# A change to a kernel

A Trainium2 kernel in raw Bass. Each change is traced through the code before it is run; then its result is given, and at the end why.

## The inputs

The reference program's inputs, by name, type and shape:

~~~text
x: float32 [8, 2048, 128]
adj: int32 [2048, 2048]
L0_gnn_W: float32 [128, 128]
L0_gnn_a: float32 [256, 1]
L0_gnn_node_weights: float32 [2048]
L0_gnn_node_bias: float32 [2048]
L0_gnn_ln_gamma: float32 [128]
L0_gnn_ln_beta: float32 [128]
L1_gnn_W_q: float32 [128, 128]
L1_gnn_W_k: float32 [128, 128]
L1_gnn_W_v: float32 [128, 128]
L1_gnn_W_o: float32 [128, 128]
L1_gnn_b_o: float32 [128]
L2_gnn_W_self: float32 [128, 128]
L2_gnn_b_self: float32 [128]
L2_gnn_W_neigh: float32 [128, 128]
L2_gnn_b_neigh: float32 [128]
L3_gnn_W: float32 [128, 128]
L3_gnn_a: float32 [256, 1]
~~~

## The kernel

This version passes the check below. Parts that the changes do not touch are left out, as marked.

~~~python
from contextlib import ExitStack
import concourse.bass as bass
from concourse import mybir
ALU = mybir.AluOpType
ACT = mybir.ActivationFunctionType
AX = mybir.AxisListType
F32 = mybir.dt.float32
F16 = mybir.dt.float16
BF16 = mybir.dt.bfloat16
I32 = mybir.dt.int32
P = 128
B = 8
N = 2048
F = 128
T = N // P
HEADS = 4
HD = F // HEADS
# ... lines 18 to 23 left out
class Scope:
# ... lines 25 to 31 left out
    def sem(self, name):
        sem = self.nc.alloc_semaphore(name=f"{self.name}_{name}")
# ... lines 34 to 45 left out
def norm_stats(nc, dve, st, tmp, done, base):
# ... lines 47 to 51 left out
    nc.vector.scalar_tensor_tensor(out=diff, in0=diff, scalar=0.25, in1=diff,
                                   op0=ALU.mult, op1=ALU.mult).then_inc(done, 1)
    dve.wait_ge(done, base + 3)
    nc.vector.tensor_scalar(ssq, ssq, 1.0 / F, LN_EPS, ALU.mult, ALU.add).then_inc(done, 1)
    dve.wait_ge(done, base + 5)
    nc.vector.tensor_tensor(var, ssq, diff, ALU.add).then_inc(done, 1)
def norm_shift(nc, dve, tmp, rstd, shift, done, rooted, roots):
    dve.wait_ge(rooted, roots)
    nc.vector.scalar_tensor_tensor(out=shift, in0=tmp[:, 0, :], scalar=-0.5, in1=rstd,
                                   op0=ALU.mult, op1=ALU.mult).then_inc(done, 1)
# ... lines 62 to 65 left out
def masks_and_nodes0(nc, io, keep):
    E = F + 2
    THREES = [range(t, min(t + 3, T)) for t in range(0, T, 3)]
    TH = len(THREES)
    with ExitStack() as stack:
# ... lines 71 to 77 left out
        h0 = [s.sb(f"h0{k}", [P, T, E]) for k in range(2)]
        h1 = s.sb("h1", [P, T, F])
        h = s.sb("h", [P, T, F + 1])
        w_in, w_mean, w = s.sb("w_in", [P, F]), s.sb("w_mean", [P, 1]), s.sb("w", [P, E])
        gamma = s.sb("gamma", [P, F])
# ... lines 83 to 99 left out
        scale = s.sb("scale", [P, T, P])
# ... lines 101 to 103 left out
        rstd_h = s.sb("rstd_h", [P, T])
# ... lines 105 to 109 left out
        weights_in, consts_ready, ident_ready = s.sem("weights_in"), s.sem("consts_ready"), s.sem("ident_ready")
# ... lines 111 to 116 left out
        counted = s.sem("counted")
        prepared, w_ready = s.sem("prepared"), s.sem("w_ready")
        chain_x, rooted_x, chain_h, rooted_h = s.sem("chain_x"), s.sem("rooted_x"), s.sem("chain_h"), s.sem("rooted_h")
        x_normed, h_turned, hT_kept = s.sem("x_normed"), s.sem("h_turned"), s.sem("hT_kept")
        projected, h0_kept, h1_ready = s.sem("projected"), s.sem("h0_kept"), s.sem("h1_ready")
        gamma_done, h_ready, h_stored = s.sem("gamma_done"), s.sem("h_ready"), s.sem("h_stored")
        own_done, scores_kept = s.sem("own_done"), s.sem("scores_kept")
        block = s.block()
        CHAIN = NORM_STEPS + 1
        CHAIN_H = 5
        def batches(eng, turn):
            turn(0, 0, 0)
            with eng.Fori(0, B // 2 - 2) as i:
                turn(2 * i + 1, 1, i)
                turn(2 * i + 2, 0, i + 1)
            for b in range(B - 3, B):
                turn(b, b % 2, b // 2)
        def last(b):
            return isinstance(b, int) and b == B - 1
        def first(b):
            return isinstance(b, int) and b == 0
        def late(b):
            return isinstance(b, int) and b >= B - 2
        @block.sync
        def _(sp):
            def load_x(b, k):
                sp.dma_start(flat(x[k][:]), node_tiles(io["x"], b)).then_inc(x_loaded[k], 16)
            def load_adj(b, k):
                rows = io["adj"].rearrange("(p t) j -> p t j", t=T)[:, bass.ds(2 * b + k, 1), :]
                sp.dma_start(adj_in[:, k, :], rows.rearrange("p one j -> p (one j)")).then_inc(adj_loaded[k], 16)
            def store_mbias(b, k):
                sp.wait_ge(mbias_ready, 2 * b + k + 1)
                sp.dma_start(io["mask_bias"][bass.ds((2 * b + k) * P, P), :], mbias[:, k, :]).then_inc(mbias_stored[k], 16)
            def store_h(b):
                sp.wait_ge(h_ready, b + 1)
                sp.dma_start(io["h_nodes"][bass.ds(b, 1)].rearrange("one p t f -> p (one t f)"), flat(h[:])).then_inc(h_stored, 16)
            def load_masks(b):
                for a in range(2):
                    sp.wait_ge(m01_ready, 2 * (b - 1) + a + 1)
                    load_adj(b, a)
                    store_mbias(b - 1, a)
            def turn(b, k, half):
                if not isinstance(b, int) or b < B - 3:
                    sp.wait_ge(x_normed, CH * (b + 2))
                    load_x(b + 3, 1 - k)
                if not late(b):
                    load_masks(b + 2)
                if not first(b):
                    store_h(b - 1)
            load_x(0, 0)
            sp.dma_start(nw[:], io["L0_gnn_node_weights"][:]).then_inc(weights_in, 16)
            sp.dma_start(nb[:], io["L0_gnn_node_bias"][:]).then_inc(weights_in, 16)
            load_adj(0, 0)
            sp.dma_start(w_in[:], io["L0_gnn_W"][:]).then_inc(weights_in, 16)
            load_x(1, 1)
            load_adj(0, 1)
            sp.dma_start(gamma[:], io["L0_gnn_ln_gamma"][0:1, :].partition_broadcast(P)).then_inc(weights_in, 16)
            sp.dma_start(beta[:], io["L0_gnn_ln_beta"][0:1, :].partition_broadcast(P)).then_inc(weights_in, 16)
            for k in range(2):
                sp.dma_start(a12[:, k, :], io["L0_gnn_a"][k:k + 1, :].partition_broadcast(P)).then_inc(weights_in, 16)
            load_masks(1)
            sp.wait_ge(x_normed, CH)
            load_x(2, 0)
            turn(0, 0, 0)
            with sp.Fori(0, B // 2 - 2) as i:
                turn(2 * i + 1, 1, i)
                turn(2 * i + 2, 0, i + 1)
            for b in range(B - 3, B):
                turn(b, b % 2, b // 2)
            for a in range(2):
                store_mbias(B - 1, a)
            store_h(B - 1)
            for k in range(2):
                sp.wait_ge(mbias_stored[k], 16 * B)
            sp.wait_ge(h_stored, 16 * B)
        @block.gpsimd
        def _(pool):
            def root_x(b):
                pool.wait_ge(x_normed, CH * b)
                norm_root(nc, pool, tmp_x, minus_half[:], rstd_x[:], chain_x, b * CHAIN + NORM_STEPS, rooted_x)
# ... lines 197 to 207 stand in the diff
            nc.gpsimd.memset(h[:, :, F:F + 1], 1.0).then_inc(consts_ready, 1)
            nc.gpsimd.memset(ones[:], 1.0).then_inc(consts_ready, 1)
            nc.gpsimd.memset(nb_parts[:], 0.0).then_inc(consts_ready, 1)
            pool.wait_ge(consts_ready, 6)
            for m in (keep["ident"], keep["ident16"]):
                nc.gpsimd.affine_select(out=m[:], in_=m[:], compare_op=ALU.not_equal, fill=1.0, base=0,
# ... lines 214 to 221 stand in the diff
                dve.wait_ge(adj_loaded[k], 16 * (b + 1))
                dve.wait_ge(mt_turned, 2 * b + k + 1)
                nc.vector.tensor_scalar(m01[:, k, :].rearrange("p (t q) -> p t q", q=P),
                                        adj_in[:, k, :].rearrange("p (q t) -> p t q", t=T), 0, None, ALU.is_gt).then_inc(m01_ready, 1)
                dve.wait_ge(m01_ready, 2 * b + k + 1)
                dve.wait_ge(mbias_stored[k], 16 * b)
                nc.vector.tensor_scalar(mbias[:, k, :], m01[:, k, :], MASKED, -MASKED,
                                        ALU.mult, ALU.add).then_inc(mbias_ready, 1)
            def stats_x(b, k, half):
                dve.wait_ge(x_loaded[k], 16 * (half + 1))
                for t in range(T):
                    ins = nc.vector.bn_stats(st_x[:, t, :], x[k][:, t, :])
                ins.then_inc(chain_x, 1)
                dve.wait_ge(chain_x, b * CHAIN + 1)
                norm_stats(nc, dve, st_x, tmp_x, chain_x, b * CHAIN + 1)
            def shift_of_x(b):
                norm_shift(nc, dve, tmp_x, rstd_x[:], shift_x[:], chain_x, rooted_x, b + 1)
            def stats_h(b, k):
                base = b * CHAIN_H
                square, ssq, var = tmp_h[:, 0, :], tmp_h[:, 1, :], tmp_h[:, 3, :]
                dve.wait_ge(h0_kept, TH * (b + 1) + 2)
                for t in range(T):
                    ins = nc.vector.bn_stats(st_h[:, t, :], h0[k][:, t, 0:F])
                ins.then_inc(chain_h, 1)
                dve.wait_ge(chain_h, base + 1)
                nc.vector.tensor_tensor(square, st_h[:, :, 1], st_h[:, :, 1], ALU.mult).then_inc(chain_h, 1)
                nc.vector.tensor_tensor(ssq, st_h[:, :, 2], st_h[:, :, 5], ALU.add).then_inc(chain_h, 1)
                dve.wait_ge(chain_h, base + 3)
                nc.vector.tensor_scalar(ssq, ssq, 1.0 / F, LN_EPS, ALU.mult, ALU.add).then_inc(chain_h, 1)
                dve.wait_ge(chain_h, base + 4)
                dve.wait_ge(rooted_h, b)
                nc.vector.tensor_tensor(var, ssq, square, ALU.add).then_inc(chain_h, 1)
            def scores(b, k):
                dve.wait_ge(rooted_h, b + 1)
                nc.vector.tensor_tensor(own[:], h0[k][:, :, F], rstd_h[:], ALU.mult).then_inc(own_done, 1)
                nc.vector.tensor_tensor(keep["s2"][:, bass.ds(b, 1), :].rearrange("p one t -> p (one t)"), h0[k][:, :, F + 1], rstd_h[:],
                                        ALU.mult).then_inc(scores_kept, 1)
                dve.wait_ge(own_done, b + 1)
                nc.vector.tensor_scalar(keep["s1"][:, bass.ds(b, 1), :].rearrange("p one t -> p (one t)"), own[:], ba_sum[:, 0:1], None,
# ... lines 261 to 268 stand in the diff
                dve.wait_ge(weights_in, 16 * 7)
                nc.vector.tensor_reduce(w_mean[:], w_in[:], AX.X, ALU.add).then_inc(prepared, 1)
                nc.vector.tensor_tensor(ga[:], a12[:], gamma[:].unsqueeze(1).to_broadcast([P, 2, F]), ALU.mult).then_inc(prepared, 1)
                for k in range(2):
                    nc.vector.tensor_tensor_reduce(out=products[:, k, :], in0=a12[:, k, :], in1=beta[:], scale=1.0, scalar=0.0,
                                                   op0=ALU.mult, op1=ALU.add, accum_out=ba[:, k:k + 1]).then_inc(prepared, 1)
                dve.wait_ge(prepared, 4)
                nc.vector.tensor_scalar(w_mean[:], w_mean[:], 1.0 / F, None, ALU.mult).then_inc(prepared, 1)
                nc.vector.tensor_tensor(ba_sum[:], ba[:, 0:1], ba[:, 1:2], ALU.add).then_inc(prepared, 1)
                dve.wait_ge(prepared, 6)
                nc.vector.tensor_scalar(w[:, 0:F], w_in[:], w_mean[:, 0:1], None, ALU.subtract).then_inc(w_ready, 1)
                dve.wait_ge(w_ready, 1)
                for k in range(2):
                    nc.vector.tensor_tensor_reduce(out=products[:, k, :], in0=w[:, 0:F], in1=ga[:, k, :], scale=1.0, scalar=0.0,
                                                   op0=ALU.mult, op1=ALU.add, accum_out=w[:, F + k:F + k + 1]).then_inc(w_ready, 1)
                dve.wait_ge(nb_turned, 1)
                nc.vector.tensor_copy(nb_rows[:], tp_ps[0:96, 0, 0:P]).then_inc(nb_kept, 1)
                dve.wait_ge(nb_kept, 1)
                nc.vector.tensor_tensor(nb_spread[:], nb_rows[:].unsqueeze(1).to_broadcast([96, T, P]),
                                        tile_of[:].unsqueeze(2).to_broadcast([96, T, P]), ALU.mult).then_inc(nb_ready, 1)
            def split_nb():
                dve.wait_ge(weights_in, 16 * 7)
                dve.wait_ge(consts_ready, 6)
                dve.wait_ge(ident_ready, 2)
                nc.vector.tensor_copy(nb_part[:, 0, :], nb[:]).then_inc(nb_split, 1)
                nc.vector.tensor_tensor(tile_of[:], keep["ident"][0:96, 0:T], keep["ident"][0:96, 32:32 + T], ALU.add).then_inc(nb_split, 1)
                dve.wait_ge(nb_split, 2)
                nc.vector.tensor_tensor(nb_left[:], nb[:], nb_part[:, 0, :], ALU.subtract).then_inc(nb_split, 1)
                nc.vector.tensor_tensor(tile_of[:], tile_of[:], keep["ident"][0:96, 64:64 + T], ALU.add).then_inc(nb_split, 1)
                nc.vector.tensor_copy(nb_parts[:, 0, 0:T], nb_part[:, 0, :]).then_inc(nb_split, 1)
                dve.wait_ge(nb_split, 5)
                nc.vector.tensor_copy(nb_part[:, 1, :], nb_left[:]).then_inc(nb_split, 1)
                dve.wait_ge(nb_split, 6)
                nc.vector.tensor_copy(nb_parts[:, 1, 0:T], nb_part[:, 1, :]).then_inc(nb_split, 1)
                nc.vector.tensor_tensor(nb_parts[:, 2, 0:T], nb_left[:], nb_part[:, 1, :], ALU.subtract).then_inc(nb_split, 1)
            def turn(b, k, half):
                if not first(b):
                    stats_h(b - 1, 1 - k)
                if not last(b):
                    mask(b + 1, 0)
                if not late(b):
                    stats_x(b + 2, k, half + 1)
                if not last(b):
                    mask(b + 1, 1)
                if not first(b):
                    scores(b - 1, 1 - k)
                if not late(b):
                    shift_of_x(b + 2)
                if not first(b):
                    affine(b - 1)
            stats_x(0, 0, 0)
            mask(0, 0)
            shift_of_x(0)
            stats_x(1, 1, 0)
            split_nb()
            mask(0, 1)
            prepare()
            shift_of_x(1)
            batches(dve, turn)
            stats_h(B - 1, 1)
            scores(B - 1, 1)
            affine(B - 1)
            dve.wait_ge(counted, 1)
            nc.vector.tensor_scalar(keep["has_deg"][:], pj_ps[:, 0, 0:T], 0.0, None, ALU.is_gt)
            nc.vector.tensor_scalar(deg[:], pj_ps[:, 0, 0:T], 1.0, None, ALU.max).then_inc(counted, 1)
            dve.wait_ge(counted, 2)
            nc.vector.reciprocal(keep["rdeg"][:], deg[:])
        @block.scalar
        def _(act):
            def keep_mask(b, k):
                act.wait_ge(mt_turned, 2 * b + k + 3)
                nc.scalar.activation(keep["mask_t"][:, :, bass.ds((2 * b + k) * P, P)], mt_ps[:, k], ACT.Copy).then_inc(mt_kept, 1)
            def norm_x(b, k, q):
                if q == 0:
                    act.wait_ge(chain_x, (b + 1) * CHAIN)
                for t in range(4 * q, 4 * q + 4):
                    ins = nc.scalar.activation(hn[k][:, t, :], x[k][:, t, :], ACT.Relu, bias=shift_x[:, t:t + 1],
                                               scale=rstd_x[:, t:t + 1])
                ins.then_inc(x_normed, 1)
            def keep_hT(b, q):
                act.wait_ge(h_turned, CH * b + q + 1)
                nc.scalar.copy(hT[:, q * BANK:(q + 1) * BANK], tp_ps[:, q % 2, :]).then_inc(hT_kept, 1)
            def keep_h0(b, k, n):
                tiles = THREES[n]
# ... lines 353 to 364 stand in the diff
                        norm_x(b + 1, 1 - k, q)
                if not first(b):
                    act.wait_ge(scores_kept, 2 * (b - 1))
                keep_hT(b, 0)
                keep_hT(b, 1)
                ahead(0)
                keep_h0(b, k, 0)
                keep_h0(b, k, 1)
                keep_hT(b, 2)
                ahead(1)
                keep_h0(b, k, 2)
                keep_hT(b, 3)
                ahead(2)
                keep_h0(b, k, 3)
                keep_mask(b, 0)
                keep_h0(b, k, 4)
# ... lines 381 to 388 stand in the diff
            act.wait_ge(weights_in, 16 * 7)
            nc.scalar.activation(nw1[:], nw[:], ACT.Identity, bias=1.0).then_inc(nw1_ready, 1)
            act.wait_ge(nw1_ready, 1)
            act.wait_ge(ident_ready, 2)
            for t in range(T):
                ins = nc.scalar.activation(scale[:, t, :], keep["ident"][:], ACT.Copy, scale=nw1[:, t:t + 1])
            ins.then_inc(scale_ready, 1)
# ... lines 396 to 402 stand in the diff
                pe.wait_ge(m01_ready, 2 * b + k + 1)
                pe.wait_ge(mt_kept, 2 * b + k + 1)
                for t in range(T):
                    mm = nc.tensor.transpose(mt_ps[:, k, t, :], m01[:, k, t * P:(t + 1) * P], keep["ident16"][:])
                mm.then_inc(mt_turned, 1)
            def turn_nodes(b, k, q):
                pe.wait_ge(x_normed, CH * b + q + 1)
                pe.wait_ge(hT_kept, CH * b + q + 1)
                nc.tensor.matmul(tp_ps[:, q % 2, :], ones[0:96, :], nb_spread[:, 4 * q:4 * q + 4, :].rearrange("k t p -> k (t p)"),
                                 start=True, stop=False, skip_group_check=True)
                for t in range(4 * q, 4 * q + 4):
                    mm = nc.tensor.matmul(tp_ps[:, q % 2, (t % 4) * P:(t % 4 + 1) * P], hn[k][:, t, :], scale[:, t, :],
                                          start=False, stop=True, skip_group_check=True)
                mm.then_inc(h_turned, 1)
            def project(b, n):
                pe.wait_ge(hT_kept, CH * b + THREES[n][-1] // 4 + 3)
                pe.wait_ge(h0_kept, TH * b + n + 1)
                for k, t in enumerate(THREES[n]):
                    mm = nc.tensor.matmul(pj_ps[:, n % 2, k * E:(k + 1) * E], hT[:, t * P:(t + 1) * P], w[:], start=True, stop=True)
                mm.then_inc(projected, 1)
            def turn(b, k, half):
                turn_nodes(b, k, 0)
                turn_nodes(b, k, 1)
                project(b, 0)
                project(b, 1)
                turn_nodes(b, k, 2)
                project(b, 2)
                turn_nodes(b, k, 3)
                project(b, 3)
                project(b, 4)
                project(b, 5)
                if not last(b):
                    turn_mask(b + 1, 0)
                    turn_mask(b + 1, 1)
            pe.sem_inc(mt_turned, 2)
            pe.wait_ge(ident_ready, 2)
            pe.wait_ge(weights_in, 16 * 7)
            pe.wait_ge(nb_split, 8)
            nc.tensor.transpose(tp_ps[0:96, 0, 0:P], nb_parts[:].rearrange("p k t -> p (k t)"), keep["ident"][:]).then_inc(nb_turned, 1)
            turn_mask(0, 0)
            turn_mask(0, 1)
            pe.wait_ge(consts_ready, 6)
            pe.wait_ge(scale_ready, 1)
            pe.wait_ge(w_ready, 3)
            pe.wait_ge(nb_ready, 1)
            batches(pe, turn)
            pe.wait_ge(mt_kept, 2 * B + 2)
            pe.wait_ge(h0_kept, TH * B + 2)
            for it in range(T):
                for jt in range(T):
                    mm = nc.tensor.matmul(pj_ps[:, 0, it:it + 1], keep["mask_t"][:, jt, it * P:(it + 1) * P], ones[:, 0:1],
                                          start=(jt == 0), stop=(jt == T - 1))
            mm.then_inc(counted, 1)
def row_shifts(nc, io, keep, name, first):
    CENTRE, HEAD = 0.65, 0.35
    with ExitStack() as stack:
        s = Scope(nc, stack, name)
        ext = s.sb("ext", [P, 2 * B])
        ext_col = s.sb("ext_col", [2 * B, 1])
        ext_diag = s.sb("ext_diag", [2 * B, 2 * B])
        ones = s.sb("ones", [2 * B, P])
        ext_all = s.sb("ext_all", [P, 2 * B])
        span = s.sb("span", [P, B])
        low, high = s.sb("low", [P, B]), s.sb("high", [P, B])
        own = s.sb("own", [P, B, T])
        other = s.sb("other", [P, B, T])
        own_e, other_e, value_e = s.sb("own_e", [P, B, T]), s.sb("other_e", [P, B, T]), s.sb("value_e", [P, B, T])
        factor = s.sb("factor", [P, B, T])
        rows = s.sb("rows", [P, P])
        ext_ps = s.ps("ext_ps", [2 * B, P])
        all_ps = s.ps("all_ps", [P, 2 * B])
        rows_ps = s.ps("rows_ps", [P, P])
        ones_ready, ext_done, ext_turned, diag_done, spread = (s.sem("ones_ready"), s.sem("ext_done"), s.sem("ext_turned"),
                                                               s.sem("diag_done"), s.sem("spread"))
        span_done, exponents, factors = s.sem("span_done"), s.sem("exponents"), s.sem("factors")
        rows_turned, rows_kept, rows_stored = s.sem("rows_turned"), s.sem("rows_kept"), s.sem("rows_stored")
        block = s.block()
        s1, s2 = keep["s1"], keep["s2"]
        by_batch = [P, B, T]
        @block.gpsimd
# ... lines 483 to 485 left out
        def _(dve):
# ... lines 487 to 491 left out
            nc.vector.tensor_scalar(ext_diag[:], keep["ident"][0:2 * B, 0:2 * B], ext_col[:, 0:1], None, ALU.mult).then_inc(diag_done, 1)
# ... lines 493 to 495 left out
            top = ext_all[:, 0:B].unsqueeze(2).to_broadcast(by_batch)
# ... lines 497 to 500 left out
            nc.vector.tensor_scalar(low[:], span[:], -CENTRE, None, ALU.mult).then_inc(span_done, 1)
            nc.vector.tensor_scalar(high[:], span[:], HEAD, None, ALU.mult).then_inc(span_done, 1)
            nc.vector.scalar_tensor_tensor(out=own[:], in0=own[:], scalar=0.0, in1=span[:].unsqueeze(2).to_broadcast(by_batch),
                                           op0=ALU.max, op1=ALU.min).then_inc(span_done, 1)
            dve.wait_ge(span_done, 7)
            nc.vector.scalar_tensor_tensor(out=own_e[:], in0=own[:], scalar=1.0 - SLOPE, in1=low[:].unsqueeze(2).to_broadcast(by_batch),
                                           op0=ALU.mult, op1=ALU.add).then_inc(exponents, 1)
            nc.vector.scalar_tensor_tensor(out=other_e[:], in0=other[:], scalar=SLOPE - 1.0,
                                           in1=low[:].unsqueeze(2).to_broadcast(by_batch), op0=ALU.mult, op1=ALU.add).then_inc(exponents, 1)
            nc.vector.tensor_tensor(value_e[:], other[:], high[:].unsqueeze(2).to_broadcast(by_batch), ALU.add).then_inc(exponents, 1)
# ... lines 511 to 534 left out
def gat_attention(nc, io, keep, name, x_in, x_out, residual_elu):
# ... lines 536 to 541 left out
    with ExitStack() as stack:
# ... lines 543 to 594 left out
        def _(dve):
            def stored_before(half, stores):
                dve.wait_ge(o_stored[1 - half], 16 * stores)
            def finish(k, half, n, stores, loads):
# ... lines 599 to 607 left out
                for it in range(IT):
                    add = h[:, k, half * IT + it, 0:F] if residual_elu else x[:, k, half * IT + it, :]
                    last = nc.vector.scalar_tensor_tensor(out=(y if residual_elu else o)[:, it, :], in0=tile(half, it)[:, 0:F],
                                                          scalar=rz[:, it:it + 1], in1=add, op0=ALU.mult, op1=ALU.add)
# ... lines 612 to 630 left out
            with dve.Fori(0, B // 2) as i:
                for g in range(STEPS):
# ... lines 633 to 638 left out
                    nc.vector.scalar_tensor_tensor(out=w[:, g % PB, :], in0=row[:, k, cols], scalar=keep["s2_08"][:, bass.ds(b, 1), jt],
                                                   in1=keep["mask_t"][:, jt, cols], op0=ALU.max, op1=ALU.mult).then_inc(w_ready, 1)
# ... lines 641 to 651 left out
        def _(act):
            def scale_h(b, k, loads):
                act.wait_ge(h_loaded[k], 16 * loads)
                nc.scalar.copy(value[:, k:k + 1, :], keep["s2_02"][:, bass.ds(b, 1), :]).then_inc(value_kept, 1)
                act.wait_ge(value_kept, b + 1)
                for t in range(T):
                    last = nc.scalar.activation(hv[:, k, t, :], h[:, k, t, :], ACT.Copy, scale=value[:, k, t:t + 1])
                last.then_inc(h_scaled, 1)
            def exp_y(n):
# ... lines 661 to 664 left out
                nc.scalar.activation(e[:], e[:], ACT.Relu, bias=1.0, scale=-1.0).then_inc(e_ready, 1)
            act.sem_inc(e_ready, 1)
            scale_h(0, 0, 1)
            with act.Fori(0, B // 2) as i:
# ... lines 669 to 672 left out
                scale_h(2 * i + 1, 1, i + 1)
# ... lines 674 to 676 left out
                with act.If(i < B // 2 - 1):
                    act.wait_ge(weighed, STEPS * i + 2 * T + PB)
                    scale_h(nc.s_assert_within(2 * i + 2, 0, B - 1, skip_runtime_bounds_check_because="only before the last i"), 0, i + 2)
# ... lines 680 to 698 left out
def nodes1(nc, io, keep):
    with ExitStack() as stack:
# ... lines 701 to 715 left out
        weights_in, consts_ready, x_loaded = s.sem("weights_in"), s.sem("consts_ready"), [s.sem(f"x_loaded{k}") for k in range(2)]
# ... lines 717 to 723 left out
        def turns(eng, first, turn, last):
            first()
# ... lines 726 to 733 left out
        def _(sp):
# ... lines 735 to 745 left out
            def first():
                load(0, 0)
                load(1, 1)
                for buf, m in ((wqk[0], "L1_gnn_W_q"), (wqk[1], "L1_gnn_W_k"), (wv, "L1_gnn_W_v")):
                    sp.dma_start(buf[:], io[m][:]).then_inc(weights_in, 16)
# ... lines 751 to 755 left out
            turns(sp, first, turn, store)
# ... lines 757 to 767 left out
        def _(dve):
# ... lines 769 to 778 left out
            def split(b, k, i, q):
# ... lines 780 to 785 left out
                for g in range(2):
                    ins = nc.vector.tensor_copy(v[k][:, g, 4 * q:4 * q + 4, :, 0:HD],
                                                v_ps[:, q % 2, :].rearrange("p (t g a d) -> p g t a d", g=2, a=2, d=HD)[:, g])
                ins.then_inc(v_kept, 1)
            def first():
                stats(0, 0, 0)
                shifts(0)
# ... lines 793 to 803 left out
            turns(dve, first, turn, lambda b, k, i: turn(b, k, i, False))
        @block.scalar
        def _(act):
            def norm(b, k, q):
                if q == 0:
                    act.wait_ge(chain, (b + 1) * CHAIN)
                for t in range(4 * q, 4 * q + 4):
                    last = nc.scalar.activation(hn[:, t, :], x[k][:, t, :], ACT.Relu, bias=shift[:, t:t + 1], scale=rstd[:, t:t + 1])
                last.then_inc(normed, 1)
            def first():
                for q in range(CH):
                    norm(0, 0, q)
# ... lines 816 to 833 left out
            turns(act, first, turn, lambda b, k, i: turn(b, k, i, False))
        @block.tensor
        def _(pe):
# ... lines 837 to 858 left out
            pe.wait_ge(weights_in, 16 * 3)
            with pe.Fori(0, B) as b:
                batch(b)
def head_attention(nc, io, keep):
# ... lines 863 to 874 left out
    with ExitStack() as stack:
# ... lines 876 to 911 left out
        def slots(first):
            return list(range(-1, UNITS)) if first else [*range(TURN), -1, *range(TURN, UNITS)]
# ... lines 914 to 969 left out
        def _(pe):
            def slot(k, chunk, u, c, first=False):
                n, buf = slots(first)[k], ring(k, c % 2)
                if n < 0 and first or not wanted(n, chunk):
# ... lines 974 to 1033 left out
        def _(dve):
            def slot(k, chunk, c, parity, masks, first=False):
                n, buf = slots(first)[k], ring(k, c % 2)
                if n < 0 and first or not wanted(n, chunk):
                    return
                due = SLOTS * chunk + k + 1
                if n < 0:
                    dve.wait_ge(mx_scored, due)
                    dve.wait_ge(shift_stored, 16 * (chunk - 1))
                    nc.vector.tensor_scalar(mshift[:], mx_ps[0:2 * RT, buf, 0, 0:P], -1.0 / SHIFT_UNIT, None,
                                            ALU.mult).then_inc(shift_ready, 1)
                    dve.wait_ge(shift_ready, chunk)
                    dve.sem_inc(mx_taken, 1)
                else:
# ... lines 1048 to 1050 left out
                    for a in range(2):
                        last = nc.vector.tensor_tensor_reduce(out=mx_ps[:, buf, a, :], in0=mx_ps[:, buf, a, :],
                                                              in1=mbias[:, t, kc * BANK:(kc + 1) * BANK], scale=1.0, scalar=-3.0e38,
# ... lines 1054 to 1059 left out
            def mask(g, i):
                if g in mine:
                    c, jt = g // T % CH, g % T
                    dve.wait_ge(exp_done, 2 * (BODY * i + g + 1) + SB)
                    nc.vector.tensor_tensor(w[:, g % PB], w[:, g % PB],
                                            keep["mask_t"][:, jt, c * BANK:(c + 1) * BANK].unsqueeze(1).to_broadcast([P, 2, BANK]),
                                            ALU.mult).then_inc(masked_dve, 1)
# ... lines 1067 to 1081 left out
        def _(act):
            def keep_rows(c, i):
                act.wait_ge(weighed, BODY * i + (c + 1) * T + PB)
                act.wait_ge(o_stored[c % 2], 64 * (CH * i + c // 2))
                for a in range(2):
                    rows = slice(2 * HD * a, 2 * HD * a + HD + 1)
                    ins = nc.scalar.copy(oe[rows, c % 2, :], o_ps[rows, c % 2, :])
                ins.then_inc(o_kept, 1)
            act.sem_inc(exp_done, SB)
            act.sem_inc(o_kept, 2)
            for i in range(B):
                for g in range(BODY):
                    act.wait_ge(weighed, BODY * i + g + 1)
                    for a in range(2):
                        n = 2 * g + a
                        act.wait_ge(scored, 2 * BODY * i + n + 1)
                        nc.scalar.activation(w[:, g % PB, a], sc_ps[:, n % SB], ACT.Exp, scale=SCALE).then_inc(exp_done, 1)
# ... lines 1099 to 1104 left out
        def _(pool):
            for i in range(B):
                for g in range(BODY):
# ... lines 1108 to 1111 left out
                    nc.gpsimd.tensor_tensor(w[:, g % PB], w[:, g % PB],
                                            keep["mask_t"][:, jt, c * BANK:(c + 1) * BANK].unsqueeze(1).to_broadcast([P, 2, BANK]),
                                            ALU.mult).then_inc(masked_pool, 1)
def nodes2(nc, io, keep):
    E = F + 2
# ... lines 1117 to 1121 left out
    with ExitStack() as stack:
# ... lines 1123 to 1175 left out
        def first(b):
            return isinstance(b, int) and b == 0
# ... lines 1178 to 1182 left out
        def _(sp):
# ... lines 1184 to 1196 left out
            def turn(b, k):
# ... lines 1198 to 1202 left out
                if not first(b):
# ... lines 1204 to 1234 left out
        def _(pool):
            def root2(b):
                if not first(b):
                    pool.wait_ge(normed2, CH * b)
                norm_root(nc, pool, tmp2, minus_half[:], rstd2[:], chain2, b * CHAIN + NORM_STEPS, rooted2)
            def root3(b):
                if not first(b):
# ... lines 1242 to 1254 left out
        def _(dve):
            def divide(b):
                dve.wait_ge(heads_loaded, 16 * (PARTS * b + 1))
                for q in range(CH):
                    nc.vector.tensor_tensor(ot[:, q * BANK:(q + 1) * BANK], ot[:, q * BANK:(q + 1) * BANK],
                                            rz[:, q * BANK:(q + 1) * BANK], ALU.mult).then_inc(divided, 1)
            def add_x1(b, k, q):
# ... lines 1262 to 1268 left out
                for t in range(4 * q, 4 * q + 4):
                    ins = nc.vector.bn_stats(st2[:, t, :], x2[k][:, t, :])
                if q == CH - 1:
                    ins.then_inc(chain2, 1)
# ... lines 1273 to 1282 left out
            def mean(b, k, half, it):
                if it == 0 and not first(b):
                    dve.wait_ge(x3_stored[k], 16 * half)
                dve.wait_ge(summed, T * b + it + 1)
                nc.vector.scalar_tensor_tensor(out=x3[k][:, it, :], in0=sum_ps[:, it % 2, 0:F], scalar=keep["rdeg"][:, it:it + 1],
                                               in1=own[k][:, it, :], op0=ALU.mult, op1=ALU.add).then_inc(part_done, 1)
                dve.wait_ge(part_done, T * b + it + 1)
                nc.vector.scalar_tensor_tensor(out=x3[k][:, it, :], in0=sum_ps[:, it % 2, F:2 * F], scalar=keep["rdeg"][:, it:it + 1],
                                               in1=x3[k][:, it, :], op0=ALU.mult, op1=ALU.add).then_inc(used, 1)
            def residual(b, k, q):
# ... lines 1293 to 1297 left out
                for t in range(4 * q, 4 * q + 4):
                    ins = nc.vector.bn_stats(st3[:, t, :], x3[k][:, t, :])
                if q == CH - 1:
                    ins.then_inc(chain3, 1)
# ... lines 1302 to 1319 left out
            def split_bo():
# ... lines 1321 to 1327 left out
                nc.vector.tensor_scalar(bo_part[0][:], bo_part[0][:], keep["ident"][:, 0:1], None, ALU.mult).then_inc(bo_done, 1)
                dve.wait_ge(bo_done, 5)
                for k in (1, 2):
                    nc.vector.scalar_tensor_tensor(out=bo_part[0][:], in0=bo_part[k][:], scalar=keep["ident"][:, k:k + 1], in1=bo_part[0][:],
                                                   op0=ALU.mult, op1=ALU.add).then_inc(bo_done, 1)
                    dve.wait_ge(bo_done, 5 + k)
                nc.vector.tensor_copy(bo_rows[:], bo_part[0][:].unsqueeze(1).to_broadcast([P, 4, F])).then_inc(bo_done, 1)
            def turn(b, k, half):
                more = not last(b)
                follows = not first(b)
# ... lines 1338 to 1363 left out
            def divide_first(q):
# ... lines 1365 to 1367 left out
                nc.vector.tensor_tensor(ot[:, q * BANK:(q + 1) * BANK], ot[:, q * BANK:(q + 1) * BANK], spread(q), ALU.mult).then_inc(divided, 1)
            def bias_tiles(tiles):
                for t in tiles:
                    nc.vector.scalar_tensor_tensor(out=bias[:, t, :], in0=bn[:], scalar=keep["has_deg"][:, t:t + 1], in1=bs[:],
                                                   op0=ALU.mult, op1=ALU.add).then_inc(bias_ready, 1)
            dve.sem_inc(used, 2)
            nc.vector.tensor_copy(hn[:, 0:CH, :].rearrange("p c (h d) -> p c h d", d=HD), keep["ident"][:, 0:HEADS * CH].rearrange("p (h c) -> p c h", c=CH)
                                  .unsqueeze(3).to_broadcast([P, CH, HEADS, HD])).then_inc(sel_ready, 1)
# ... lines 1376 to 1422 left out
        def _(act):
            def norm2(b, k, q):
                if q == 0:
                    act.wait_ge(chain2, (b + 1) * CHAIN)
                    if not first(b) and not (isinstance(b, int) and b == 1):
                        act.wait_ge(turned3, CH * (b - 1))
                    act.wait_ge(turned2, CH * b)
                for t in range(4 * q, 4 * q + 4):
                    ins = nc.scalar.activation(hn[:, t, :], x2[k][:, t, :], ACT.Relu, bias=shift2[:, t:t + 1], scale=rstd2[:, t:t + 1])
                ins.then_inc(normed2, 1)
# ... lines 1433 to 1438 left out
            def norm3(b, k):
# ... lines 1440 to 1442 left out
                for t in range(T):
                    ins = nc.scalar.activation(hn[:, t, :], x3[k][:, t, :], ACT.Relu, bias=shift3[:, t:t + 1], scale=rstd3[:, t:t + 1])
                    if last(b) and t % 4 == 3 and t < T - 1:
                        ins.then_inc(normed3, 1)
                ins.then_inc(normed3, 1)
# ... lines 1448 to 1450 left out
            def keep_h(b, n):
                tiles = THREES[n]
                if n == 0 and not first(b):
# ... lines 1454 to 1460 left out
            def turn(b, k):
                more, follows = not last(b), not first(b)
# ... lines 1463 to 1504 left out
        def _(pe):
            def project(b, q):
                pe.wait_ge(divided, CH * b + q + 1)
                if not (first(b) and q == 0):
# ... lines 1509 to 1514 left out
            def turn2(b, q):
# ... lines 1516 to 1518 left out
                elif not first(b) and not (isinstance(b, int) and b == 1):
                    pe.wait_ge(hT3_kept, CH * (b - 1))
                elif not first(b):
# ... lines 1522 to 1525 left out
            def features2(b, r):
                pe.wait_ge(hT_kept, CH * b + r // 2 + 1)
                if not (first(b) and r < 2):
# ... lines 1529 to 1554 left out
            def features3(b, n):
                pe.wait_ge(hT3_kept, CH * b + THREES[n][-1] // 4 + 1)
                if not (first(b) and n == 0):
# ... lines 1558 to 1561 left out
            def turn(b, k):
                more, follows = not last(b), not first(b)
# ... lines 1564 to 1671 left out
~~~

## The check

Each version is built for the chip and then run in the instruction-level simulator with its race detector on. The run must end, and the outputs must be finite and agree with the reference within bounds. A version can fail by a data race, a semaphore race, a deadlock, NaN or inf, wrong values, a read of memory that it has not written, or a refusal by the build. The simulator fills memory that was never written with NaN and refuses most reads of bytes that still belong to an earlier tile. The race detector takes semaphore waits and drains, with what follows from them, as order. Queue order serves between TensorE's matmuls and transposes, except in the row-tile case below; on another engine it does not order a compute instruction's write after an earlier compute instruction's read, whatever the distance. It also counts as data races, when nothing orders them, two engines on one PSUM bank and 32-partition quadrant, reads included; two matmuls from different row tiles of one tiling mode into one bank and quadrant; and two Pool instructions in which different Q7 cores both read or both write the same 16 partitions, the cores being counted from each operand's start partition. A wait on an engine's compute instruction covers its earlier compute instructions. Most reads of SBUF or PSUM bytes last written under another tensor's name are refused, padding included.

## Change 1, to the kernel above

~~~diff
--- before.py
+++ after.py
@@ -197,11 +197,19 @@
             def root_h(b):
                 pool.wait_ge(h1_ready, b)
                 norm_root(nc, pool, tmp_h, minus_half[:], rstd_h[:], chain_h, (b + 1) * CHAIN_H, rooted_h)
+            def scale_h(b, k):
+                pool.wait_ge(rooted_h, b + 1)
+                pool.wait_ge(h_ready, b)
+                nc.gpsimd.tensor_tensor(h1[:], h0[k][:, :, 0:F], rstd_h[:].unsqueeze(2).to_broadcast([P, T, F]), ALU.mult).then_inc(gamma_done, 1)
+                pool.wait_ge(gamma_done, b + 1)
+                nc.gpsimd.tensor_tensor(h1[:], h1[:], gamma[:].unsqueeze(1).to_broadcast([P, T, F]), ALU.mult).then_inc(h1_ready, 1)
             def turn(b, k, half):
                 if not first(b):
                     root_h(b - 1)
                 if not late(b):
                     root_x(b + 2)
+                if not first(b):
+                    scale_h(b - 1, 1 - k)
             nc.gpsimd.memset(minus_half[:], -0.5).then_inc(consts_ready, 1)
             nc.gpsimd.memset(keep["ident"][:], 0.0).then_inc(consts_ready, 1)
             nc.gpsimd.memset(keep["ident16"][:], 0.0).then_inc(consts_ready, 1)
@@ -214,8 +222,10 @@
                                         pattern=[[-1, P]], channel_multiplier=1).then_inc(ident_ready, 1)
             root_x(0)
             root_x(1)
+            pool.wait_ge(weights_in, 16 * 7)
             batches(pool, turn)
             root_h(B - 1)
+            scale_h(B - 1, 1)
         @block.vector
         def _(dve):
             def mask(b, k):
@@ -261,8 +271,6 @@
                                         ALU.add).then_inc(scores_kept, 1)
             def affine(b):
                 dve.wait_ge(h1_ready, b + 1)
-                nc.vector.tensor_tensor(h1[:], h1[:], gamma[:].unsqueeze(1).to_broadcast([P, T, F]), ALU.mult).then_inc(gamma_done, 1)
-                dve.wait_ge(gamma_done, b + 1)
                 dve.wait_ge(h_stored, 16 * b)
                 nc.vector.tensor_tensor(h[:, :, 0:F], h1[:], beta[:].unsqueeze(1).to_broadcast([P, T, F]), ALU.add).then_inc(h_ready, 1)
             def prepare():
@@ -353,12 +361,6 @@
                 act.wait_ge(projected, TH * b + n + 1)
                 nc.scalar.copy(h0[k][:, tiles[0]:tiles[0] + len(tiles), :],
                                pj_ps[:, n % 2, 0:len(tiles) * E].rearrange("p (t f) -> p t f", f=E)).then_inc(h0_kept, 1)
-            def norm_h(b, k):
-                act.wait_ge(rooted_h, b + 1)
-                act.wait_ge(h_ready, b)
-                for t in range(T):
-                    ins = nc.scalar.activation(h1[:, t, :], h0[k][:, t, 0:F], ACT.Copy, scale=rstd_h[:, t:t + 1])
-                ins.then_inc(h1_ready, 1)
             def turn(b, k, half):
                 def ahead(q):
                     if not last(b):
@@ -381,8 +383,6 @@
                 ahead(3)
                 keep_h0(b, k, 5)
                 keep_mask(b, 1)
-                if not first(b):
-                    norm_h(b - 1, 1 - k)
             act.sem_inc(mt_kept, 2)
             act.sem_inc(hT_kept, 2)
             act.sem_inc(h0_kept, 2)
@@ -396,7 +396,6 @@
             for q in range(CH):
                 norm_x(0, 0, q)
             batches(act, turn)
-            norm_h(B - 1, 1)
         @block.tensor
         def _(pe):
             def turn_mask(b, k):
~~~

### Trace

Step 1. The diff, hunk by hunk.
- Pool gains `scale_h(b, k)`: two tensor_tensor instructions on `h1`, reading `h0[k]`, `rstd_h` and `gamma`, with semaphores `rooted_h`, `h_ready`, `gamma_done`, `h1_ready`. It is called last in Pool's `turn` as `scale_h(b - 1, 1 - k)`.
- Pool gains `pool.wait_ge(weights_in, 16 * 7)` before `batches`, and a final `scale_h(B - 1, 1)`.
- DVE's `affine` loses the gamma multiply and its `gamma_done` wait.
- ACT loses `norm_h`, whose waits were `rooted_h >= b + 1` and `h_ready >= b`, whose reads were `h0` and `rstd_h`, and which wrote `h1`. Three pieces go: the definition, the call in `turn`, and the tail call.

Step 2. Operand legality. `h0[k][:, :, 0:F]` is [128, 16, 128] out of E = 130. `rstd_h` [128, 16] broadcasts to [P, T, F], and `gamma` [128, 128] broadcasts over T. Everything is made by `s.sb`, so nothing lies in PSUM, which GpSimd cannot touch. All operands start at partition 0, so each Q7 core stays on its own 16 partitions. Nothing is refused here.

Step 3. Are the weights present? `weights_in` is raised by `nw`, `nb`, `w_in`, `gamma`, `beta` and two `a12` rows: 7 loads, 112. The wait asks for 16 * 7 = 112, so every load has landed before Pool reads `gamma`.

Step 4. `h1` on Pool itself. The first multiply raises `gamma_done` to b + 1; the second waits for `gamma_done >= b + 1` before it reads and rewrites `h1`. With the DVE increment removed, Pool is the only source of `gamma_done`. Trip b = 0 waits 1, b = 3 waits 4, b = 7 waits 8. The read after write is closed by `pool.wait_ge(gamma_done, b + 1)`.

Step 5. `h1` between Pool and DVE. `affine(b)` waits `h1_ready >= b + 1`, raised by the second multiply. The next overwrite, `scale_h(b + 1)`, waits `h_ready >= b + 1`, which `affine(b)` raises after its read of `h1`. Both directions are ordered. At b = 0 the wait `h_ready >= 0` is trivially met, and nothing earlier uses `h1`.

Step 6. `rstd_h`. `root_h(b)` waits `h1_ready >= b`, so both multiplies of `scale_h(b - 1)` are complete. Its `norm_root` is passed the chain value `(b + 1) * CHAIN_H`; the body is left out. DVE's `stats_h(b)` supplies that value, and it is queued after `scores(b - 1)`, the other reader. The first multiply reads after `pool.wait_ge(rooted_h, b + 1)`. No printed line leaves this open.

Step 7. Can the new order on Pool close a cycle? Take turn b = 1.
- Pool `root_h(0)` needs `stats_h(0)`, which is first in DVE turn 1.
- Pool `root_x(3)` needs `x_normed >= 4 * 3`, that is, ACT's `norm_x(2)` in ACT turn 1. ACT turn 1 waits only `scores_kept >= 0` at its head.
- `scale_h(0)` then needs `rooted_h >= 1` and `h_ready >= 0`, both met.
- DVE `scores(0)` and `shift_of_x(3)` need the two roots, and `affine(0)` needs `scale_h(0)`. None of these is a prerequisite of Pool's earlier work.

A middle trip, b = 4: `scale_h(3)` needs `h_ready >= 3`, from `affine(2)` in DVE turn 3. At the tail, `scale_h(7, 1)` needs `h_ready >= 7`, from `affine(6)` in DVE turn 7. The printed waits show no deadlock.

Step 8. `h0`, whose reader changed engine. Before, `norm_h` read `h0` on ACT, and ACT also overwrites it in `keep_h0`; the reader now sits on Pool. The buffer of batch 0 is `h0[0]`, and batch 2 rewrites it: `keep_h0(2, 0, 0)` in ACT turn 2. Pool reads it in `scale_h(0, 0)`, the last call of Pool turn 1. Does ACT wait for that read by any route?

Step 9. The waits of ACT turn 2 up to `keep_h0(2, 0, 0)`, one at a time.
- `act.wait_ge(scores_kept, 2 * (b - 1))` asks for 2, that is, DVE `scores(0)` in DVE turn 1. That needs `rooted_h >= 1`, which Pool raises before `scale_h(0)`. In DVE's turn, `scores` stands before `affine(0)`, the only DVE call that waits for `h1_ready`. The read is not covered.
- `keep_hT(2, 0)` and `keep_hT(2, 1)` wait `h_turned`. PE's `turn_nodes(2, q)` waits `x_normed` and `hT_kept`, both raised by ACT. PE's preceding `turn_mask(2, ...)` needs `m01_ready` from `mask(2, ...)` in DVE turn 1, still before `affine(0)`.
- `ahead(0)` runs `norm_x(3, 1, 0)`, waiting `chain_x >= 4 * CHAIN`. That ends with `shift_of_x(3)` in DVE turn 1, again before `affine(0)`. It depends on Pool's `root_x(3)`, which Pool's turn issues before `scale_h(0, 0)`, so completion of the root covers only earlier Pool work.
- `keep_h0` waits `projected >= 6 * 2 + 1 = 13`. `project(2, 0)` waits `hT_kept` and `h0_kept`, both ACT counts.

None of these counts implies that the first multiply of `scale_h(0)` has read `h0[0]`.

Step 10. Could a later count help in other trips? For ACT turn b the covering point would be `h1_ready >= b - 1`, `gamma_done >= b - 1`, or DVE work after `affine(b - 2)`. ACT now has no wait on `h1_ready`, `gamma_done` or `h_ready`; the `h_ready` wait left with `norm_h`. DVE turn b work, such as `mask(b + 1, 0)`, reaches ACT only in turn b + 1. Pool's `root_x(b + 1)` does follow `scale_h(b - 3)`, so batch b - 3 is covered, but that is the other buffer. At b = 7, `norm_x` is skipped by `if not last(b)`, leaving even fewer waits. The pair is therefore unordered for b = 2 to 7: Pool reads columns 0:F of all 16 tiles of `h0[k]`, while ACT writes tiles 0 to 2 and onwards. The engines are independent, and the Trainium skill's big-picture page calls unsynchronised access to one memory a real hazard.

Step 11. `stats_h` and `scores` read `h0` on DVE, and the `scores_kept` wait covers both, so only the Pool read is exposed. `h[:, :, 0:F]` is still guarded by `dve.wait_ge(h_stored, 16 * b)`.

Step 12. Weighing. Operands, counts and progress hold on the printed lines. The one fault is a write after read on `h0`, from Pool's `scale_h(b - 2)` to ACT's `keep_h0(b)`, without a semaphore path in any schedule. A detector that takes only waits and drains, with what follows from them, as order should report it in turn 2. Damaged values would be a later consequence and depend on timing. The forecast is a data race.

Verdict before the run: it fails with a data race (chance of passing: 4 in 100).

### Result

The version failed with a data race.

~~~text
RaceCondition: Single-core race (core 0)
WRITE(p0_h00) without proper synchronization with prior op READ(p0_h00) which is Pool instruction #19, but this WRITE is only synchronized with Pool instructions through #18.
Prior Instruction I-277 :  PL TensorTensor wait:S[p0_h_ready]>=R[Pool_tmp_255] out=[dt.float32@p0_h1_set:[[2048, 128], [1, 2048]]] in=[dt.float32@p0_h00_set:[[2080, 128], [130, 16], [1, 128]], dt.float32@p0_rstd_h_set:[[16, 128], [1, 16], [0, 128]]] op=AluOpType.mult  update:S[p0_gamma_done]++1
Current Instruction I-1138 : ACT TensorCopy wait:S[p0_projected]>=R[Activation_tmp_1135] out=[dt.float32@p0_h00_set:[[2080, 128], [1, 390]]] in=[dt.float32@p0_pj_ps_set:[[1024, 128], [1, 390]]]  update:S[p0_h0_kept]++1
~~~

## Trying a fix

Steps 8 to 10 found this: Pool #19 is `scale_h`'s first multiply reading `p0_h00` (`h0[0]`); ACT's 390-column write (3 × 130) is a three-tile `keep_h0`, covered only through #18. ACT needs `gamma_done >= b - 1`, the earliest count proving that read complete.

~~~diff
--- before.py
+++ after.py
@@ -368,4 +368,5 @@
                 if not first(b):
                     act.wait_ge(scores_kept, 2 * (b - 1))
+                    act.wait_ge(gamma_done, b - 1)
                 keep_hT(b, 0)
                 keep_hT(b, 1)
~~~

Batch b - 2 raises `gamma_done` to b - 1, so all six `keep_h0` writes of turn b follow its read. The new risk is a cycle, but `scale_h(b - 2)` stands behind `root_x(b + 1)`, whose `x_normed` count ends with `norm_x(b)` in ACT turn b - 1; its other inputs are also earlier. Pool alone raises `gamma_done`, serially. A hidden fault in left-out lines remains possible, but the printed orders favour a pass. Chance of passing: 92 in 100.

The patched version passed the check.

The run confirms that the added wait closes the race, with no deadlock or wrong value; the patched version was not run on a chip. It cures the fault and keeps the change whole. It stands at the head of ACT's turn, so `keep_hT(b, 0)`, `keep_hT(b, 1)` and `ahead(0)`, which do not touch `h0`, also wait for the first multiply of `scale_h(b - 2)`; by the printed lines a wait just before `keep_h0(b, k, 0)` would order the same writes, but that place was not run. One sentence of the try does not hold at b = 7: Pool turn 6 is late, so there is no `root_x(8)`, and `scale_h(5, 1)` follows `root_h(5)` directly, whose inputs on the printed lines also come before ACT turn 7.

## Why change 1 failed

The rule, from the check, is that a write must be ordered after an earlier read of the same bytes on another engine, by semaphore waits or drains and what follows from them.

In the passing kernel `norm_h(0, 0)` read `h0[0]` on ACT itself. `project(2, 0)` waits `hT_kept >= 11`, which is 2 + 8 + 1, raised by `keep_hT(2, 0)` after `norm_h`; `projected` carried that back to ACT. On Pool the read has no such route.

The trace in hindsight. The forecast of a data race was right. Steps 8 to 10 decided it and hold: they named the Pool read and the ACT write, and walked the ACT waits one at a time. Step 6 touched `norm_root`, whose body is left out, and closed only on printed lines. The passing run of the patched version found no deadlock, as step 7 expected. The damaged values that step 12 names as a later consequence were not shown by a run.

To carry over. When a buffer's reader moves from the engine that also overwrites the buffer to another engine, check that the overwriting engine's waits or drains, directly or through other engines, imply that the new reader has finished, since the removed block's order came from that engine's own counts.
